# A change to a kernel

A Trainium2 kernel in raw Bass. Each change is traced through the code before it is run; then its result is given, and at the end why.

## The inputs

From the reference program:

~~~python
kernel_name = 'mk_flamingo_gated_d1_seqx_r4_7100e9'
~~~

The reference program's inputs, by name, type and shape:

~~~text
x: float32 [32, 112, 256]
ctx_1024: float32 [32, 375, 256]
g_xattn: float32 [1]
g_ffn: float32 [1]
L0_xattn_wq: float32 [256, 256]
L0_xattn_bq: float32 [256]
L0_xattn_wk: float32 [256, 256]
L0_xattn_bk: float32 [256]
L0_xattn_wv: float32 [256, 256]
L0_xattn_bv: float32 [256]
L0_xattn_wo: float32 [256, 256]
L0_xattn_bo: float32 [256]
L0_ffn_router_w: float32 [256, 8]
L0_ffn_w1: float32 [256, 1024]
L0_ffn_b1: float32 [1024]
L0_ffn_w2: float32 [1024, 256]
L0_ffn_b2: float32 [256]
~~~

## The kernel

This version passes the check below. Parts that the changes do not touch are left out, as marked.

~~~python
from contextlib import ExitStack
import concourse.bass as bass
from concourse import mybir
F32 = mybir.dt.float32
F32R = mybir.dt.float32r
ALU = mybir.AluOpType
ACT = mybir.ActivationFunctionType
AX = mybir.AxisListType
NB, SQ, D = 32, 112, 256
SK = 375
SKP = SK + 1
NH, DH = 16, 16
NPAIR = NH // 2
FF, NE = 1024, 8
GB = 2
NG = NB // GB
TOK = GB * SQ
DC = D // 128
FC = FF // 128
KC, KN = 3, SK // 3
SCALE = float(DH) ** -0.5
EPS = 1e-5
# ... lines 23 to 31 stand in the diff
        word, _, late = word.replace("-", "+-").partition("+")
        name, _, i = word.partition(".")
# ... lines 34 to 81 stand in the diff
    plan, last, kept = {}, 1, {}
    for k in range(FIRST, LAST + 1):
        for stage in order_of(k):
            op, i, late = stage
# ... lines 86 to 95 left out
BANKS = bank_plan()
class At:
    def __init__(self, it, k):
# ... lines 99 to 104 stand in the diff
        self.order = order_of(k)
        self.exists = not isinstance(it, int) or 0 <= k < NB
    def shift(self, d):
        return At(self.it, self.k + d)
    def count(self, per, off=0):
# ... lines 110 to 115 stand in the diff
    for s, v in waits:
        if past(v):
            engine.wait_ge(s, v)
            engine.sem_inc(passed, 1)
def build(nc, x, ctxT, g_xattn, g_ffn, wq, bq, wk, bk, wv, bv, wo, bo, wr, w1, b1, w2, b2, out):
    with ExitStack() as ctx:
        def sb(name, shape, dt=F32):
            return ctx.enter_context(nc.sbuf_tensor(name, shape, dt))
        def ps(name):
            return ctx.enter_context(nc.psum_tensor(name, [128, 512], F32))
        def sem(name):
            return ctx.enter_context(nc.semaphore(name))
# ... lines 128 to 134 stand in the diff
        W2 = [sb("W2_HI", [128, FC, D], F32R), sb("W2_LO", [128, FC, D], F32R)]
        BQ = sb("BQ", [128, DC])
# ... lines 137 to 140 left out
        B2 = sb("B2", [SQ, D])
        GATE = sb("GATE", [128, 2])
        TG = sb("TG", [128, 2])
        IDENT = sb("IDENT", [128, 128])
# ... lines 145 to 152 left out
        XN = sb("XN", [SQ, GB, D])
        XT = [sb("XT_HI", [128, DC, TOK], F32R), sb("XT_LO", [128, DC, TOK], F32R)]
        QHI = sb("QHI", [128, DC, TOK], F32R)
        QLO = sb("QLO", [128, DC, TOK], F32R)
        QS = sb("QS", [128, 2, 2, NPAIR, TOK], F32R)
# ... lines 158 to 164 stand in the diff
        PROBS = sb("PROBS", [128, KC * NH * SQ])
# ... lines 166 to 172 stand in the diff
        VE2 = sb("VE2", [SQ, GB])
        RSTD2 = sb("RSTD2", [SQ, GB])
        HG = sb("HG", [128, HR, TOK])
        HT = [sb("HT_HI", [128, FC, TOK], F32R), sb("HT_LO", [128, FC, TOK], F32R)]
# ... lines 177 to 184 left out
        WT = sb("WT", [SQ, GB])
        QD = nc.dram_tensor("q_parts", (2, 2, 64, DC * TOK), F32, kind="Internal").ap()
        S_BANK = [ps("S0"), ps("S1")]
        T_BANK = [ps("T0"), ps("T1")]
        P_BANK = [ps("P0"), ps("P1")]
        OT = ps("OT")
        TR = ps("TR")
        sp_passed = sem("sp_passed")
        dve_passed = sem("dve_passed")
        pool_passed = sem("pool_passed")
        wk_loaded = sem("wk_loaded")
# ... lines 196 to 201 stand in the diff
        wr_split = sem("wr_split")
        w_split = sem("w_split")
        bias_loaded = sem("bias_loaded")
        proj_loaded = sem("proj_loaded")
        rest_loaded = sem("rest_loaded")
# ... lines 207 to 228 left out
        xthi_done = sem("xthi_done")
        xtlo_done = sem("xtlo_done")
# ... lines 231 to 243 left out
        s_ready = sem("s_ready")
        max_done = sem("max_done")
        mt_ready = sem("mt_ready")
        mhi_done = sem("mhi_done")
        mlo_done = sem("mlo_done")
# ... lines 249 to 251 left out
        pv_done = sem("pv_done")
        au_done = sem("au_done")
        ot_turned = sem("ot_turned")
# ... lines 255 to 260 stand in the diff
        stats2_done = sem("stats2_done")
        mv2_done = sem("mv2_done")
# ... lines 263 to 266 left out
        x2thi_done = sem("x2thi_done")
        x2tlo_done = sem("x2tlo_done")
# ... lines 269 to 274 left out
        lg_ready = sem("lg_ready")
# ... lines 276 to 279 left out
        zr_done = sem("zr_done")
        pr_done = sem("pr_done")
# ... lines 282 to 297 stand in the diff
        THIRD = NH * SQ
# ... lines 299 to 304 stand in the diff
            c = slice(2 * (i - 4), 2 * (i - 3))
            return (w2[c.start * 128:c.stop * 128].rearrange("(c p) n -> p c n", p=128),
                    W_IN.rearrange("p (c n) -> p c n", c=2), W2[0][:, c, :], W2[1][:, c, :])
        def head(h):
            return 2 * NPAIR // DC * (h // 2 % DC) + 2 * (h // 2 // DC) + h % 2
        def move_k(engine, b, high):
            for p in (0, 2, 1, 3):
                slots = KS[32 if high else 0:96 if high else 32, b.ring, DC * p:DC * (p + 1), :]
                part = (KHI if high else KLO)[32 * p:32 * p + 32, :, :].rearrange("p c n -> p (c n)").bitcast(F32)
                if high:
                    part = part.unsqueeze(1).to_broadcast([32, 2, DC * SKP])
                engine.dma_start(slots.rearrange("p c n -> p (c n)").bitcast(F32),
                                 part).then_inc(khi_moved if high else klo_moved, 16)
        SPLIT = {"wk": (WK_IN, WK, wk_loaded, wk_split), "wq": (WQ_IN, WQ, wq_loaded, wq_split),
# ... lines 319 to 325 left out
        def _(sp):
            def load(dst, src, loaded):
                sp.dma_start(dst, src).then_inc(loaded, 16)
# ... lines 329 to 336 left out
            def step(now):
                for op, i, late in now.order:
                    b = now.shift(-late)
                    nxt, nn, n4 = b.shift(1), b.shift(2), b.shift(4)
                    prv, ng, pg = b.shift(-1), b.shift(GB), b.shift(-LAG)
                    if op == "ld":
# ... lines 343 to 359 left out
                        if i == 7:
                            load(X[:, 1, :, :], x[GB:2 * GB].rearrange("j q d -> q j d"), x_loaded[1])
                    if op == "lw":
# ... lines 363 to 379 stand in the diff
                        sp.dma_start(QS[96:97, prv.gpar, :, :, cols].bitcast(F32), MHI[:, :].bitcast(F32)).then_inc(m_loaded, 16)
                        held(sp, sp_passed, (mlo_done, prv.count(1, 1)))
                        sp.dma_start(QS[97:98, prv.gpar, :, :, cols].bitcast(F32), MLO[:, :].bitcast(F32)).then_inc(m_loaded, 16)
# ... lines 383 to 395 left out
                    if op == "cl" and n4.exists:
                        src = ctxT[n4.k:n4.k + 1].rearrange("o p (c n) -> (o p) c n", c=DC)
# ... lines 398 to 408 left out
                    if op == "xl" and b.exists and b.shift(2 * GB).exists:
                        src = x[at(b.group(GB, 2 * GB), GB)].rearrange("j q d -> q j d")
# ... lines 411 to 419 left out
        def _(pool):
# ... lines 421 to 426 left out
            def step(now):
                for op, i, late in now.order:
# ... lines 429 to 487 left out
                    if op == "l1" and ng.exists:
                        held(pool, pool_passed, (mv1_done, ng.group(GB, GB)))
                        if ng.k == 0:
                            pool.wait_ge(mhalf_done, 1)
                        rstd(MV1[:, :], VE1, RSTD1, ve1_done, rstd1_done, ng.group(1, 1))
# ... lines 493 to 506 stand in the diff
                        pool.tensor_tensor(X[:, nxt.gquad, :, :], X[:, nxt.gquad, :, :],
                                           BO[:, :].unsqueeze(1).to_broadcast([SQ, GB, D]), ALU.add).then_inc(xb_done, 1)
                        latest[0] = (xb_done, nxt.group(1, 1))
            run(pool, step)
        @block.scalar
        def _(act):
            def step(now):
                for stage in now.order:
                    op, i, late = stage
# ... lines 516 to 529 stand in the diff
                            act.wait_ge(st_ready, nn.count(12, -36))
                        act.wait_ge(khi_done if i == 0 else klo_done, nn.count(2, 2))
                        move_k(act, nn, i == 0)
                    if op == "cx":
                        act.wait_ge(ct_loaded, 16)
                        act.activation(CT[0][:, 0, :, 0:SK], CTRAW[:, :, :], ACT.Copy).then_inc(ct_hi_done, 1)
# ... lines 536 to 538 left out
                    if op == "mt" and prv.exists:
# ... lines 540 to 546 stand in the diff
                        act.wait_ge(k_ready, nn.count(2, i + 1))
                        if past(nn.count(64)):
                            act.wait_ge(khi_moved, nn.count(64))
                        act.activation(KHI[:, i, :], bank[:, 0:SKP], ACT.Identity,
# ... lines 551 to 559 stand in the diff
                        act.wait_ge(q_ready, ng.group(DC, i + 1))
                        if past(ng.group(32)):
                            act.wait_ge(qhi_stored, ng.group(32))
# ... lines 563 to 574 left out
                    if op == "au" and prv.exists:
# ... lines 576 to 578 left out
                        act.activation(AU[:, :], OT[:, 0:4 * SQ], ACT.Copy).then_inc(au_done, 1)
                    if op == "n2" and pp2.exists:
# ... lines 581 to 591 stand in the diff
                            free = (i - HR) // 2 + 1
                            act.wait_ge(*((odd_split, free) if (i - HR) % 2 else (htlo_done, pg.group(FC, free))))
# ... lines 594 to 600 stand in the diff
                    if op == "rx" and pg.exists:
# ... lines 602 to 605 left out
        def _(dve):
            def step(now):
                for stage in now.order:
                    op, i, late = stage
# ... lines 610 to 616 stand in the diff
                    if op == "zq":
                        dve.memset(QS[:, 0, 1, :, :].bitcast(F32), 0.0).then_inc(qs_high_zeroed, 1)
                    if op == "zo":
                        dve.memset(OT[:, :], 0.0).then_inc(ot_zeroed, 1)
                    if op in SPLIT and op in LOW_ON_DVE:
                        raw_in, parts, _, split = SPLIT[op]
# ... lines 623 to 631 left out
                    if op == "wr":
# ... lines 633 to 635 left out
                        dve.tensor_tensor(WR2[:, :, 1, :], WR[:, :, :], WR2[:, :, 0, :].bitcast(F32),
                                          ALU.subtract).then_inc(wr_split, 1)
                    if op == "mt" and prv.exists:
# ... lines 639 to 645 stand in the diff
                        if i == 0 and past(b.count(1, -1)):
                            dve.wait_ge(mt_ready, b.count(1, -1))
# ... lines 648 to 659 left out
                    if op == "q" and ng.exists:
# ... lines 661 to 663 left out
                        if past(ng.group(32)):
                            dve.wait_ge(qlo_stored, ng.group(32))
                        dve.scalar_tensor_tensor(out=QLO[:, i, :], in0=bank[:, 0:TOK],
                                                 scalar=BQ[:, i:i + 1], in1=QHI[:, i, :].bitcast(F32),
# ... lines 668 to 676 stand in the diff
                        turned = TR[0:SQ, 0:512].rearrange("p (s j e) -> p s j e", s=4, j=4)
                        dve.wait_ge(ot_turned, pp2.count(1, 1))
                        dve.reciprocal(RINV[:, :, :], turned[:, :, :, DH]).then_inc(rinv_done, 1)
                        dve.wait_ge(rinv_done, pp2.count(1, 1))
                        if past(pp2.count(1)):
                            dve.wait_ge(an_turned, pp2.count(1))
# ... lines 683 to 688 stand in the diff
                        if pp2.j == 0 and past(pp2.group(16, -16)):
                            dve.wait_ge(out_stored, pp2.group(16, -16))
                        x1 = X1[:, pp2.gpar, pp2.j, :]
# ... lines 692 to 707 left out
                    if op == "xn" and ng.exists:
                        dve.wait_ge(rstd1_done, ng.group(1, 1))
                        for t in range(GB):
                            dve.tensor_scalar(XN[:, t, :], X[:, ng.gquad, t, :], MV1[:, t, 0:1], RSTD1[:, t:t + 1],
                                              ALU.subtract, ALU.mult).then_inc(xn_done, 1)
                    if op in ("xt", "x2t"):
# ... lines 714 to 720 stand in the diff
                        for t in range(GB):
                            dve.tensor_scalar(XN[:, t, :], X1[:, lg.gpar, t, :], MV2[:, lg.gpar, t, 0:1],
                                              RSTD2[:, t:t + 1], ALU.subtract, ALU.mult).then_inc(x2n_done, 1)
# ... lines 724 to 734 left out
                    if op == "rw" and pg.exists:
# ... lines 736 to 753 left out
                        if i == 5:
                            dve.wait_ge(zr_done, pg.group(4, 4))
                            dve.tensor_tensor(WN[:, :, :], PR[:, :, :],
                                              ZR[:, 3, :].unsqueeze(2).to_broadcast([SQ, GB, 2]),
                                              ALU.mult).then_inc(wn_done, 1)
                        if i == 6:
                            dve.wait_ge(wn_done, n)
                            dve.tensor_reduce(WS[:, :], WN[:, :, :], AX.X, ALU.add).then_inc(ws_done, 1)
# ... lines 762 to 775 stand in the diff
                            dve.wait_ge(dn_ready, pg.group(GB))
# ... lines 777 to 790 left out
        def _(pe):
            last = {0: [], 1: [], "TR": []}
            def take(bank, read_sem, value):
                for s, n in last[bank]:
                    pe.wait_ge(s, n)
                last[bank] = [(read_sem, value)]
            def exact(out, lhs, rhs, chunks=range(DC), first=0, last=DC - 1):
                for c in chunks:
                    for n, (a, w) in enumerate(((0, 0), (0, 1), (1, 0))):
                        mm = pe.matmul(out, lhs(a, c), rhs(w, c), start=(c == first and n == 0),
                                       stop=(c == last and n == 2))
                return mm
            def step(now):
                for stage in now.order:
                    op, i, late = stage
                    b = now.shift(-late)
                    nn, prv, pp2 = b.shift(2), b.shift(-1), b.shift(-2)
# ... lines 808 to 816 stand in the diff
                                pe.wait_ge(qs_low_zeroed, 1)
                                pe.wait_ge(qs_high_zeroed, 1)
                            if b.k == GB:
                                pe.wait_ge(qs_next_zeroed, 1)
                            pe.wait_ge(khi_moved, b.count(64, 64))
                            pe.wait_ge(klo_moved, b.count(64, 64))
                            pe.wait_ge(qs_loaded, b.group(QS_LOADS * 16, QS_LOADS * 16))
                        if past(b.count(16, i - 1)):
                            pe.wait_ge(max_done, b.count(16, i - 1))
                        pe.matmul(S_BANK[i % 2][0:SQ, 0:SKP], QS[0:96, b.gpar, i % 2, i // 2, b.j * SQ:(b.j + 1) * SQ],
                                  KS[0:96, b.ring, i // 2, :], start=True, stop=True).then_inc(s_ready, 1)
                    if op == "st" and prv.exists:
                        pp, k = i // KC, i % KC
# ... lines 830 to 835 left out
                        for r in range(2):
                            pair = 2 * pp + r
                            mm = pe.matmul(T_BANK[i % 2][0:KN, r * 2 * SQ:(r + 1) * 2 * SQ],
# ... lines 839 to 842 left out
                    if op == "pv" and prv.exists:
# ... lines 844 to 850 left out
                        pe.wait_ge(exp_done, prv.count(12, KC * (i + 1)))
                        for k in range(KC):
# ... lines 853 to 859 stand in the diff
                        take("TR", an_done, pp2.count(1, 1))
                        pe.wait_ge(au_done, pp2.count(1, 1))
                        for s in range(4):
                            mm = pe.transpose(TR[0:SQ, s * 128:(s + 1) * 128], AU[:, s * SQ:(s + 1) * SQ],
# ... lines 864 to 873 stand in the diff
                    if op == "wo" and pp2.exists:
# ... lines 875 to 885 stand in the diff
                            pe.wait_ge(wk_split, 2)
                            pe.wait_ge(pads_zeroed, 2)
                        if i == 0:
                            pe.wait_ge(ct_lo_done, nn.count(1, 1))
                        exact(P_BANK[p][:, 0:SKP], lambda part, c: WK[part][:, c, i * 128:(i + 1) * 128],
                              lambda part, c: CT[part][:, nn.par, c, :]).then_inc(k_ready, 1)
                    if op == "v" and nn.exists:
# ... lines 893 to 895 left out
                        if i == 0:
                            pe.wait_ge(ct_lo_done, nn.count(1, 1))
# ... lines 898 to 910 stand in the diff
                        take(p, qlo_done, ng.group(DC, i + 1))
                        if b.k == -GB:
                            pe.wait_ge(wq_split, 2)
                        pe.wait_ge(xtlo_done, ng.group(1, 1))
# ... lines 915 to 931 stand in the diff
                    if op == "rt" and pg.exists:
                        take("TR", lg_done, pg.group(1, 1))
                        if pg.k == 0:
                            pe.wait_ge(wr_split, 2)
                        for t in range(GB):
                            for n, (kc, part) in enumerate((kc, part) for kc in range(DC) for part in XT):
                                mm = pe.matmul(TR[0:SQ, t * 2 * NE:(t + 1) * 2 * NE],
                                               part[:, kc, t * SQ:(t + 1) * SQ],
                                               WR2[:, kc, :, :].rearrange("p h e -> p (h e)"),
                                               start=(n == 0), stop=(n == 2 * DC - 1))
                        mm.then_inc(lg_ready, 1)
# ... lines 943 to 956 stand in the diff
                        mm = exact(P_BANK[p][0:SQ, 0:D], lambda part, c: HT[part][:, c, i * SQ:(i + 1) * SQ],
                                   lambda part, c: W2[part][:, c, :],
                                   range(0, FC // 2) if op == "dh" else range(FC // 2, FC), last=FC - 1)
# ... lines 960 to 998 left out
~~~

## The check

Each version is built for the chip and then run in the instruction-level simulator with its race detector on. The run must end, and the outputs must be finite and agree with the reference within bounds. A version can fail by a data race, a semaphore race, a deadlock, NaN or inf, wrong values, a read of memory that it has not written, or a refusal by the build. The simulator fills memory that was never written with NaN and refuses most reads of bytes that still belong to an earlier tile.

## Change 1, to the kernel above

~~~diff
--- before.py
+++ after.py
@@ -23,9 +23,11 @@
 LAG = 4
 LAST_PAIR = NB - GB
 RING = 4
+VRING = 3
 VW = DH + 1
 HR = 3
 W_PART = 512
+WO_PART = 2
 def stages(text):
     out = []
     for word in text.split():
@@ -34,48 +36,44 @@
         out.append((name, int(i or 0), int(late or 0)))
     return out
 ORDER = [stages(text) for text in (
-    """st.5+1 dh.0+2 s.11+1 n2+1 dn.0+2 st.6+1 wo+1 x2n+2 st.7+1 s.12+1 st.8+1 dh.1+2 st.9+1 dn.1+2 kd.0+1
-       x2t s.13+1 st.10+1 s.14+1 kd.1+1 ql+1 k.0 k.1 s.15+1 st.11+1 lo.0 rt pv.0+1 pv.1+1 xn rx rw.0 rw.1
-       pv.2+1 mt cl+1 pv.3+1 rw.2 rw.3 s.0 up.0 m s.1 up.1 s.2 up.2 lo.1 s.3 au+1 up.3 s.4 up.4 lo.2 s.5
-       kd.0 up.5 s.6 lo.3 lo.4 up.6 s.7 xl n1 ct s.8 up.7 s.9 v.2+1 ct-1 st.0 s.10 st.1 kd.1 s.11 rw.4 v.0
-       s.12 lo.5 xt s.13 v.1 cl st.2 s.14 st.3 v.2 lo.6 rw.5 st.4 s.15 ol+1 rw.6 q.0 st.5 s.0-1 st.6 q.1""",
-    """mt st.7+1 s.1 st.8+1 s.2 k.0 st.9+1 st.10+1 s.3 k.1 st.11+1 pv.0+1 pv.1+1 pv.2+1 l1-1 pv.3+1 m s.4
-       au+1 rw.7+1 s.5 st.0 v.0 n2+1 s.6 st.1 s.7 v.1 st.2 st.3 s.8 s.9 n1 wo+1 st.4 s.10 qs+1 lo.7+1 xb+2""")]
+    """n1+1 xt mt pv.0+1 pv.1+1 pv.2+1 pv.3+1 m au+1 n2+1 s.0 s.1 q.0 kd.0+1 kd.1+1 s.2 q.1 s.3 st.0 wo+1 s.4 st.1
+       dh.0+2 s.5 st.2 qs dn.0+2 x2n+2 s.6 st.3 xl dh.1+2 s.7 st.4 dn.1+2 ol+2 s.8 st.5 v.0+1 s.9 st.6 v.1+1
+       s.10 st.7 v.2+1 ct s.11 st.8 cl s.12 k.0 st.9 s.13 k.1 st.10 s.14 st.11 s.15""",
+    """n1+1 x2t+1 mt pv.0+1 pv.1+1 pv.2+1 pv.3+1 m au+1 n2+1 s.0 rt+1 s.1 ql kd.0+1 kd.1+1 up.0+1 lo.0+1 s.2 rx+1
+       up.1+1 lo.1+1 s.3 rw.0+1 up.2+1 lo.2+1 s.4 rw.1+1 wo+1 up.3+1 lo.3+1 s.5 rw.2+1 up.4+1 lo.4+1 s.6 rw.3+1
+       up.5+1 lo.5+1 s.7 rw.4+1 up.6+1 lo.6+1 s.8 rw.5+1 up.7+1 lo.7+1 s.9 rw.6+1 st.0 v.0+1 st.1 rw.7+1 l1-1
+       s.10 st.2 v.1+1 st.3 xn-1 s.11 st.4 v.2+1 ct st.5 cl s.12 st.6 xb+2 st.7 s.13 k.0 st.8 st.9 s.14 k.1
+       st.10 st.11 s.15""")]
 SPECIAL = {k: stages(text) for k, text in (
     (-3, """"""),
-    (-2, """zp zq zr ld.3 zi wk ld.2 zh cx wq l1 xn tg ld.1 wv k.0 k.1 xt ct v.0 bo ka.0 ld.0 l1-2 q.0 ld.5 q.1
-       xn-2 xt-2 ld.4 ld.6 v.1 w.0 v.2"""),
-    (-1, """k.0 l1-3 ct v.0 wl xn-3 lw.0 k.1 q.0-1"""),
-    (0, """s.0 s.1 cl+3 q.1 s.2 zy v.1+1 s.3 s.4 s.5 on+1 s.6 v.2+1 s.7 s.8 k.0 s.9 s.10 k.1 s.11 ld.7 qs+2 v.0
-       s.12 ct xl s.13 v.1 w.1 s.14 s.15 kd.1+2 ql+1 v.2 cl+2 s.0-1"""),
-    (1, """mt zo s.1 s.2 kd.0+2 v.0 zv s.3 s.4 v.1 kd.1+2 ct s.5 xt-1 s.6 st.0 xb+2 on+1 st.1 s.7 cl+2 wr k.0
-       st.2 s.8 qs+1 lw.1 s.9 st.3 k.1 st.4 kd.0+1 s.10 q.0-1 cl+1 st.5 s.11 m q.1-1 s.12 st.6 w.2 lw.2 pv.0
-       ct-1 s.13 st.7 s.14 st.8 s.15 v.2"""),
-    (2, """mt pv.1+1 on+1 s.0 s.1 pv.2+1 s.2 s.3 st.9+1 st.10+1 s.4 s.5 kd.1+2 ql+1 st.11+1 s.6 cl+1 st.0 s.7
-       st.1 s.8 st.2 s.9 pv.3+1 w.3 au+1 s.10 s.11 st.3 v.0 s.12 st.4 s.13 v.1 st.5 s.14 st.6 s.15 k.0 w.4
-       s.0-1"""),
-    (3, """mt kd.1+2 s.1 m+1 st.7+1 k.1+1 lw.3 st.8+1 v.2+1 st.9+1 kd.0+2 s.2 s.3 n1+1 xl+1 pv.0+1 st.10+1
-       st.11+1 s.4 pv.1+1 w.5 st.0 st.1 s.5 s.6 pv.2+1 pv.3+1 n2+1 ct au+1 lw.4 st.2 s.7 s.8 k.0 st.3 st.4
-       cl+1 on+1 n1 k.1 st.5 w.6 s.9 s.10 st.6 pv.0 qs+1 wo+1 s.11 n2 m lw.5 v.0 wo st.7 s.12 st.8 pv.1 s.13
-       st.9 x2n+1 v.1 s.14 kd.0+1 s.15 st.10 kd.1+1 lw.6 v.2 st.11 x2t-1 s.0-1 pv.2 pv.3 w.7"""),
-    (4, """mt lo.0 l1 s.1 up.0 s.2 up.1 rt lo.1 lo.2 ql+1 s.3 up.2 au+1 s.4 up.3 lo.3 up.4 s.5 s.6 k.0 lo.4 k.1
-       s.7 s.8 lw.7 kd.0+1 n1 up.5 up.6 ct s.9 up.7 kd.1+1 s.10 v.0 st.0 xn s.11 st.1 n2 s.12 v.1 st.2 lo.5
-       s.13 rx st.3 s.14 xt xb+3 st.4 xl pv.0 m s.15 st.5 st.6 s.0-1 q.0 q.1 lo.6"""),
-    (5, """mt cl+2 st.7+1 s.1 st.8+1 k.0 s.2 rw.0+1 lo.7+1 st.9+1 st.10+1 rw.1+1 l1-1 rw.2+1 rw.3+1 k.1 s.3 ct
-       st.11+1 kd.0+1 kd.1+1 cl+1 pv.1+1 pv.2+1 pv.3+1 s.4 au+1 v.2+1 s.5 st.0 st.1 s.6 v.0 m s.7 st.2 s.8
-       st.3 rw.4+1 wo+1 st.4 qs+1 n1 rw.5+1 rw.6+1 s.9 xb+2 v.1 rw.7+1 s.10"""),
-    (32, """st.5+1 s.11+1 n2+1 pv.0+1 st.6+1 s.12+1 st.7+1 s.13+1 wo+1 s.14+1 st.8+1 st.9+1 s.15+1 x2n+2 dh.0+2
-       mt pv.1+1 pv.2+1 x2t st.10+1 st.11+1 dn.0+2 rt st.0 st.1 rx dh.1+2 st.2 rw.0 rw.1 rw.2 rw.3 st.3 au+1
-       rw.4 pv.3+1 st.4 st.5 dn.1+2 st.6 rw.5 st.7 pv.0 rw.6 rw.7 lo.0 st.8 st.9 pv.1 st.10 st.11 n1 up.0
-       lo.1 up.1 m pv.2 ol+1 lo.2 pv.3 n2"""),
-    (33, """au+1 up.2+1 lo.3+1 up.3+1 lo.4+1 n1 up.4+1 lo.5+1 wo+1 n2 up.5+1 wo up.6+1 up.7+1 x2n+1 dh.0+1 ol
-       dh.1+1"""),
-    (34, """x2t dn.0+2 lo.6+2 rt dn.1+2 lo.7+2 rx rw.0 up.0 up.1 lo.0 rw.1 lo.1 lo.2 up.2 up.3 lo.3 rw.2 rw.3
-       rw.4 up.4 up.5 lo.4 lo.5 up.6 lo.6 ol-1 rw.5 rw.6 up.7 lo.7 dh.0 rw.7 dh.1 dn.0 dn.1"""),
+    (-2, """zp zq zr ld.3 zi wk ld.2 zh cx wq l1 xn tg ld.1 wv k.0 k.1 xt ct v.0 bo ka.0 ld.0 l1-2 q.0 ld.5 q.1 xn-2
+       ld.4 ld.6 v.1 w.0 v.2"""),
+    (-1, """k.0 ct v.0 wl lw.0 k.1 v.1 v.2"""),
+    (0, """s.0 s.1 cl+3 xt s.2 zy q.0 s.3 s.4 q.1 s.5 on+1 s.6 k.0 s.7 s.8 k.1 s.9 v.0 s.10 ld.7 qs+2 v.1 s.11 kd.1+2
+       ql+1 cl+2 kd.0+1 kd.1+1 ct xl s.12 w.1 s.13 v.2 lw.1 s.14 s.15"""),
+    (1, """mt m zo zv cl+2 kd.0+1 kd.1+1 s.0 s.1 qs s.2 s.3 l1-1 xn-1 ct cl+1 s.4 k.0 s.5 st.0 lw.2 on+1 wr s.6 st.1
+       k.1 st.2 s.7 st.3 st.4 s.8 st.5 w.2 s.9 st.6 lw.3 s.10 st.7 s.11 st.8 xb+2 s.12 st.9 s.13 cl st.10 s.14
+       st.11 s.15 ql"""),
+    (2, """n1+1 xt mt pv.0+1 pv.1+1 pv.2+1 pv.3+1 m au+1 n2+1 s.0 s.1 q.0 kd.0+1 kd.1+1 s.2 q.1 s.3 on+1 st.0 wo+1 s.4
+       st.1 dh.0+2 s.5 w.3 st.2 qs dn.0+2 x2n+2 s.6 lw.4 st.3 xl dh.1+2 s.7 st.4 dn.1+2 ol+2 s.8 st.5 v.0+1 s.9
+       w.4 st.6 v.1+1 s.10 lw.5 st.7 v.2+1 ct s.11 st.8 cl s.12 k.0 st.9 s.13 k.1 st.10 s.14 st.11 s.15"""),
+    (3, """n1+1 x2t+1 mt pv.0+1 pv.1+1 pv.2+1 pv.3+1 m au+1 n2+1 s.0 rt+1 s.1 ql kd.0+1 kd.1+1 up.0+1 lo.0+1 s.2 rx+1
+       up.1+1 lo.1+1 s.3 on+1 rw.0+1 up.2+1 lo.2+1 s.4 rw.1+1 wo+1 up.3+1 lo.3+1 s.5 w.5 rw.2+1 up.4+1 lo.4+1
+       s.6 lw.6 rw.3+1 up.5+1 lo.5+1 s.7 rw.4+1 up.6+1 lo.6+1 s.8 rw.5+1 up.7+1 lo.7+1 s.9 w.6 rw.6+1 st.0 v.0+1
+       st.1 rw.7+1 l1-1 s.10 lw.7 st.2 v.1+1 st.3 xn-1 s.11 st.4 v.2+1 ct st.5 cl s.12 st.6 xb+2 st.7 s.13 k.0
+       st.8 st.9 s.14 k.1 st.10 st.11 s.15"""),
+    (4, """n1+1 xt mt pv.0+1 pv.1+1 pv.2+1 pv.3+1 m au+1 n2+1 s.0 s.1 q.0 kd.0+1 kd.1+1 s.2 q.1 s.3 st.0 wo+1 s.4 st.1
+       dh.0+2 s.5 w.7 st.2 qs dn.0+2 x2n+2 s.6 lw.8 st.3 xl dh.1+2 s.7 st.4 dn.1+2 ol+2 s.8 st.5 v.0+1 s.9 w.8
+       st.6 v.1+1 s.10 st.7 v.2+1 ct s.11 st.8 cl s.12 k.0 st.9 s.13 k.1 st.10 s.14 st.11 s.15"""),
+    (33, """pv.0+1 pv.1+1 pv.2+1 pv.3+1 au+1 x2t+1 n1+1 n2+1 rt+1 up.0+1 lo.0+1 wo+1 n1 rx+1 up.1+1 lo.1+1 rw.0+1 up.2+1
+       lo.2+1 rw.1+1 n2 up.3+1 lo.3+1 rw.2+1 wo up.4+1 lo.4+1 rw.3+1 up.5+1 lo.5+1 x2n+1 rw.4+1 up.6+1 lo.6+1
+       rw.5+1 up.7+1 lo.7+1 rw.6+1 rw.7+1"""),
+    (34, """dh.0+2 dn.0+2 x2t rt rx dh.1+2 dn.1+2 ol+2 rw.0 up.0 up.1 lo.0 rw.1 lo.1 lo.2 up.2 up.3 lo.3 rw.2 rw.3 rw.4
+       up.4 up.5 lo.4 lo.5 up.6 lo.6 rw.5 rw.6 up.7 lo.7 dh.0 rw.7 dh.1 dn.0 dn.1 ol"""),
     (35, """"""),
 )}
 FIRST, LAST = -3, NB + LAG - 1
-BATCH = {"k": 2, "v": 2, "q": GB, "wo": -2, "up": -LAG, "dh": -LAG, "dn": -LAG}
+BATCH = {"k": 2, "v": 2, "q": GB, "xt": GB, "n2": -2, "wo": -2, "x2t": -LAG, "up": -LAG, "dh": -LAG, "dn": -LAG}
 def order_of(k):
     return SPECIAL.get(k, ORDER[k % GB])
 def bank_plan():
@@ -99,6 +97,7 @@
         self.it, self.k = it, k
         self.j = k % GB
         self.ring = k % RING
+        self.vring = k % VRING
         self.par = k % 2
         self.gpar = (k // GB) % 2
         self.gquad = (k // GB) % 4
@@ -110,6 +109,8 @@
         return self.it * (8 * per) + self.k * per + off
     def group(self, per=1, off=0):
         return self.it * (8 // GB * per) + (self.k // GB) * per + off
+def ROUTED(pg):
+    return pg.shift(-GB)
 def past(value):
     return not isinstance(value, int) or value > 0
 def held(engine, passed, *waits):
@@ -128,7 +129,7 @@
         WQ = [sb("WQ_HI", [128, DC, D], F32R), sb("WQ_LO", [128, DC, D], F32R)]
         WK = [sb("WK_HI", [128, DC, D], F32R), sb("WK_LO", [128, DC, D], F32R)]
         WV = [sb("WV_HI", [128, DC, D], F32R), sb("WV_LO", [128, DC, D], F32R)]
-        WO = sb("WO", [128, DC, D])
+        WO = [sb("WO_HI", [128, DC, D], F32R), sb("WO_LO", [128, DC, D], F32R)]
         WR = sb("WR", [128, DC, NE])
         WR2 = sb("WR2", [128, DC, 2, NE], F32R)
         W1 = [sb("W1_HI", [128, DC, FF], F32R), sb("W1_LO", [128, DC, FF], F32R)]
@@ -158,7 +159,7 @@
         KHI = sb("KHI", [128, DC, SKP], F32R)
         KLO = sb("KLO", [128, DC, SKP], F32R)
         KS = sb("KS", [128, RING, NPAIR, SKP], F32R)
-        VA = sb("VA", [KN, RING, KC, NH, VW])
+        VA = sb("VA", [KN, VRING, KC, NH, VW])
         NEGM = sb("NEGM", [SQ, 2, NH])
         MHI = sb("MHI", [NH, SQ], F32R)
         MLO = sb("MLO", [NH, SQ], F32R)
@@ -166,7 +167,7 @@
         AU = sb("AU", [128, 4 * SQ])
         RINV = sb("RINV", [SQ, 4, 4])
         AN = sb("AN", [SQ, 4, 4, DH])
-        ANT = sb("ANT", [128, DC, SQ])
+        ANT = [sb("ANT_HI", [128, DC, SQ], F32R), sb("ANT_LO", [128, DC, SQ], F32R)]
         X1 = sb("X1", [SQ, 2, GB, D])
         BST2 = sb("BST2", [SQ, GB, 6])
         MV2 = sb("MV2", [SQ, 2, GB, 2])
@@ -196,6 +197,7 @@
         wv_loaded = sem("wv_loaded")
         wq_loaded = sem("wq_loaded")
         w_loaded = sem("w_loaded")
+        wo_loaded = sem("wo_loaded")
         wk_split = sem("wk_split")
         wv_split = sem("wv_split")
         wq_split = sem("wq_split")
@@ -255,6 +257,7 @@
         rinv_done = sem("rinv_done")
         an_done = sem("an_done")
         an_turned = sem("an_turned")
+        anthi_done = sem("anthi_done")
         ant_done = sem("ant_done")
         wo_ready = sem("wo_ready")
         x1_done = sem("x1_done")
@@ -282,16 +285,15 @@
         wn_done = sem("wn_done")
         ws_done = sem("ws_done")
         wt_done = sem("wt_done")
-        b2w_done = sem("b2w_done")
         x1b_done = sem("x1b_done")
         dn_ready = sem("dn_ready")
         y_done = sem("y_done")
         out_stored = sem("out_stored")
         QS_LOADS = 3 * 2
         N_PROJ = 1 + 2
-        N_REST = 1 + 2 + 1 + 4
-        TURNED = TR[:, 0:DC * TOK].rearrange("p (c n) -> p c n", c=DC)
-        B2W = XN[:, 0, :]
+        N_REST = 1 + 2 + 1
+        TURNED = [bank[:, 0:DC * TOK].rearrange("p (c n) -> p c n", c=DC) for bank in P_BANK]
+        MT = S_BANK[1][0:NH, SKP + 8:SKP + 8 + SQ]
         PT = PROBS[:, :].rearrange("p (k n) -> p k n", k=KC)
         def raw(first, chunks, width):
             return PROBS[:, first:first + chunks * width].rearrange("p (c n) -> p c n", c=chunks)
@@ -299,6 +301,9 @@
         WK_IN, WV_IN, WQ_IN = raw(0, DC, D), raw(THIRD, DC, D), raw(2 * THIRD, DC, D)
         W_IN = HG[:, :, :].rearrange("p r n -> p (r n)")[:, 0:W_PART]
         def w_part(i):
+            if i == WO_PART:
+                return None, W_IN.rearrange("p (c n) -> p c n", c=DC), WO[0][:, :, :], WO[1][:, :, :]
+            i -= i > WO_PART
             if i < 4:
                 c, n = i % 2, slice(W_PART * (i // 2), W_PART * (i // 2 + 1))
                 return w1[c * 128:(c + 1) * 128, n], W_IN, W1[0][:, c, n], W1[1][:, c, n]
@@ -363,17 +368,19 @@
                         src, raw_in, _, _ = w_part(i)
                         if i:
                             sp.wait_ge(w_split, 2 * i)
-                        load(raw_in, src, w_loaded)
+                        if i == WO_PART:
+                            for r in range(2):
+                                for c in range(DC):
+                                    load(raw_in[64 * r + 32 * c:64 * r + 32 * c + 32, :, :],
+                                         wo[128 * c + 32 * r:128 * c + 32 * r + 96].rearrange(
+                                             "(k r) n -> r k n", r=32)[:, 0:3:2, :], wo_loaded)
+                        else:
+                            load(raw_in, src, w_loaded)
                     if op == "wl":
                         load(B1[:, :], b1, rest_loaded)
                         load(BO[:, :], bo.partition_broadcast(SQ), rest_loaded)
                         load(B2[:, :], b2.partition_broadcast(SQ), rest_loaded)
                         load(WR[:, :, :], wr.rearrange("(c p) n -> p c n", p=128), rest_loaded)
-                        for i in range(2):
-                            for c in range(DC):
-                                load(WO[64 * i + 32 * c:64 * i + 32 * c + 32, :, :],
-                                     wo[128 * c + 32 * i:128 * c + 32 * i + 96].rearrange("(k r) n -> r k n", r=32)[:, 0:3:2, :],
-                                     rest_loaded)
                     if op == "m" and prv.exists:
                         cols = slice(prv.j * SQ, (prv.j + 1) * SQ)
                         held(sp, sp_passed, (mhi_done, prv.count(1, 1)))
@@ -493,14 +500,6 @@
                     if op == "x2n" and lg.exists:
                         held(pool, pool_passed, (mv2_done, lg.group(GB, GB)))
                         rstd(MV2[:, lg.gpar], VE2, RSTD2, ve2_done, rstd2_done, lg.group(1, 1))
-                    if op == "rw" and i == 7 and pg.exists and pg.k != LAST_PAIR:
-                        for t in range(GB):
-                            held(pool, pool_passed, (wt_done, pg.group(1, 1)), (x1b_done, pg.group(GB, t)))
-                            pool.tensor_scalar(B2W, B2[:, :], WT[:, t:t + 1], None, ALU.mult).then_inc(b2w_done, 1)
-                            pool.wait_ge(b2w_done, pg.group(GB, t + 1))
-                            pool.tensor_tensor(X1[:, pg.gpar, t, :], X1[:, pg.gpar, t, :], B2W,
-                                               ALU.add).then_inc(x1b_done, 1)
-                        latest[0] = (x1b_done, pg.group(GB, GB))
                     if op == "xb" and b.shift(1).exists:
                         nxt = b.shift(1)
                         held(pool, pool_passed, (xn_done, nxt.group(GB, GB)))
@@ -516,14 +515,18 @@
                     b = now.shift(-late)
                     nn, prv, pp2 = b.shift(2), b.shift(-1), b.shift(-2)
                     ng, pg = b.shift(GB), b.shift(-LAG)
-                    bank = P_BANK[BANKS.get((now.k, stage), 0)]
+                    p = BANKS.get((now.k, stage), 0)
+                    bank = P_BANK[p]
                     if op in SPLIT:
                         raw_in, parts, loaded, split = SPLIT[op]
                         act.wait_ge(loaded, 16)
                         act.activation(parts[0][:, :, :], raw_in, ACT.Copy).then_inc(split, 1)
                     if op == "w":
                         _, raw_in, high, _ = w_part(i)
-                        act.wait_ge(w_loaded, 16 * (i + 1))
+                        if i == WO_PART:
+                            act.wait_ge(wo_loaded, 64)
+                        else:
+                            act.wait_ge(w_loaded, 16 * (i + (i < WO_PART)))
                         act.activation(high, raw_in, ACT.Copy).then_inc(w_split, 1)
                     if op == "ka" and nn.exists:
                         if past(nn.count(12, -36)):
@@ -540,7 +543,7 @@
                         act.wait_ge(mt_ready, prv.count(1, 1))
                         if past(prv.count(32)):
                             act.wait_ge(m_loaded, prv.count(32))
-                        act.activation(MHI[:, :], TR[0:NH, 0:SQ], ACT.Copy).then_inc(mhi_done, 1)
+                        act.activation(MHI[:, :], MT, ACT.Copy).then_inc(mhi_done, 1)
                     if op == "k" and nn.exists:
                         if nn.k == 0:
                             act.wait_ge(bias_loaded, 32)
@@ -551,9 +554,9 @@
                                        bias=BK[:, i:i + 1]).then_inc(khi_done, 1)
                     if op == "xt" and ng.exists:
                         act.wait_ge(xt_ready, ng.group(1, 1))
-                        if pg.exists:
-                            act.wait_ge(lg_ready, pg.group(1, 1))
-                        act.activation(XT[0][:, :, :], TURNED, ACT.Copy).then_inc(xthi_done, 1)
+                        if ROUTED(pg).exists:
+                            act.wait_ge(lg_ready, ROUTED(pg).group(1, 1))
+                        act.activation(XT[0][:, :, :], TURNED[p], ACT.Copy).then_inc(xthi_done, 1)
                     if op == "q" and ng.exists:
                         if ng.k == 0:
                             act.wait_ge(bias_loaded, 32)
@@ -581,11 +584,11 @@
                         act.wait_ge(an_turned, pp2.count(1, 1))
                         if past(pp2.count(1)):
                             act.wait_ge(wo_ready, pp2.count(1))
-                        act.activation(ANT[:, :, :], TR[:, 0:DC * SQ].rearrange("p (c q) -> p c q", c=DC),
-                                       ACT.Copy).then_inc(ant_done, 1)
+                        act.activation(ANT[0][:, :, :], bank[:, 0:DC * SQ].rearrange("p (c q) -> p c q", c=DC),
+                                       ACT.Copy).then_inc(anthi_done, 1)
                     if op == "x2t" and pg.exists:
                         act.wait_ge(x2t_ready, pg.group(1, 1))
-                        act.activation(XT[0][:, :, :], TURNED, ACT.Copy).then_inc(x2thi_done, 1)
+                        act.activation(XT[0][:, :, :], TURNED[p], ACT.Copy).then_inc(x2thi_done, 1)
                     if op == "up" and pg.exists:
                         act.wait_ge(up_ready, pg.group(FC, i + 1))
                         if pg.k == LAST_PAIR and i >= HR:
@@ -594,7 +597,7 @@
                         elif past(pg.group(FC, i + 1 - HR)):
                             act.wait_ge(htlo_done, pg.group(FC, i + 1 - HR))
                         if pg.k == 0 and i == 0:
-                            act.wait_ge(w_split, 16)
+                            act.wait_ge(w_split, 18)
                             act.wait_ge(rest_loaded, 16 * N_REST)
                         act.activation(HG[:, i % HR, :], bank[:, 0:TOK], ACT.Gelu_apprx_tanh,
                                        bias=B1[:, i:i + 1]).then_inc(gelu_done, 1)
@@ -610,7 +613,8 @@
                     b = now.shift(-late)
                     nn, prv, pp2 = b.shift(2), b.shift(-1), b.shift(-2)
                     ng, lg, pg = b.shift(GB), b.shift(-GB), b.shift(-LAG)
-                    bank = P_BANK[BANKS.get((now.k, stage), 0)]
+                    p = BANKS.get((now.k, stage), 0)
+                    bank = P_BANK[p]
                     if op == "zp":
                         for part in CT:
                             dve.memset(part[:, :, :, SK:SKP].bitcast(F32), 0.0).then_inc(pads_zeroed, 1)
@@ -639,7 +643,7 @@
                         dve.wait_ge(mhi_done, prv.count(1, 1))
                         if past(prv.count(32)):
                             dve.wait_ge(m_loaded, prv.count(32))
-                        dve.tensor_tensor(MLO[:, :], TR[0:NH, 0:SQ], MHI[:, :].bitcast(F32),
+                        dve.tensor_tensor(MLO[:, :], MT, MHI[:, :].bitcast(F32),
                                           ALU.subtract).then_inc(mlo_done, 1)
                     if op == "s" and b.exists:
                         dve.wait_ge(s_ready, b.count(16, i + 1))
@@ -668,9 +672,9 @@
                                                  op0=ALU.add, op1=ALU.subtract).then_inc(qlo_done, 1)
                     if op == "v" and nn.exists:
                         dve.wait_ge(v_ready, nn.count(3, i + 1))
-                        if i == 0 and past(nn.count(4, -12)):
-                            dve.wait_ge(pv_done, nn.count(4, -12))
-                        dve.tensor_tensor(VA[:, nn.ring, i, :, 0:DH],
+                        if i == 0 and past(nn.count(4, -8)):
+                            dve.wait_ge(pv_done, nn.count(4, -8))
+                        dve.tensor_tensor(VA[:, nn.vring, i, :, 0:DH],
                                           bank[0:KN, 0:D].rearrange("p (h d) -> p h d", h=NH),
                                           BV[:, :].rearrange("p (h d) -> p h d", h=NH), ALU.add).then_inc(v_done, 1)
                     if op == "n1" and pp2.exists:
@@ -683,6 +687,10 @@
                         dve.tensor_tensor(AN[:, :, :, :], turned[:, :, :, 0:DH],
                                           RINV[:, :, :].unsqueeze(3).to_broadcast([SQ, 4, 4, DH]),
                                           ALU.mult).then_inc(an_done, 1)
+                    if op == "n2" and pp2.exists:
+                        dve.wait_ge(anthi_done, pp2.count(1, 1))
+                        dve.tensor_tensor(ANT[1][:, :, :], bank[:, 0:DC * SQ].rearrange("p (c q) -> p c q", c=DC),
+                                          ANT[0][:, :, :].bitcast(F32), ALU.subtract).then_inc(ant_done, 1)
                     if op == "wo" and pp2.exists:
                         dve.wait_ge(wo_ready, pp2.count(1, 1))
                         dve.wait_ge(xb_done, pp2.group(1, 1))
@@ -714,7 +722,7 @@
                         g, ready, done = (ng, xthi_done, xtlo_done) if op == "xt" else (pg, x2thi_done, x2tlo_done)
                         if g.exists:
                             dve.wait_ge(ready, g.group(1, 1))
-                            dve.tensor_tensor(XT[1][:, :, :], TURNED, XT[0][:, :, :].bitcast(F32),
+                            dve.tensor_tensor(XT[1][:, :, :], TURNED[p], XT[0][:, :, :].bitcast(F32),
                                               ALU.subtract).then_inc(done, 1)
                     if op == "x2n" and lg.exists:
                         dve.wait_ge(rstd2_done, lg.group(1, 1))
@@ -762,14 +770,13 @@
                         if i == 7:
                             dve.wait_ge(ws_done, n)
                             if past(pg.group(GB)):
-                                dve.wait_ge(x1b_done, pg.group(GB))
+                                dve.wait_ge(y_done, pg.group(GB))
                             dve.tensor_scalar(WT[:, :], WS[:, :], TG[0:SQ, 1:2], None, ALU.mult).then_inc(wt_done, 1)
-                            if pg.k == LAST_PAIR:
-                                dve.wait_ge(wt_done, n)
-                                for t in range(GB):
-                                    rows = X1[:, pg.gpar, t, :]
-                                    dve.scalar_tensor_tensor(out=rows, in0=B2[:, :], scalar=WT[:, t:t + 1], in1=rows,
-                                                             op0=ALU.mult, op1=ALU.add).then_inc(x1b_done, 1)
+                            dve.wait_ge(wt_done, n)
+                            for t in range(GB):
+                                rows = X1[:, pg.gpar, t, :]
+                                dve.scalar_tensor_tensor(out=rows, in0=B2[:, :], scalar=WT[:, t:t + 1], in1=rows,
+                                                         op0=ALU.mult, op1=ALU.add).then_inc(x1b_done, 1)
                     if op == "lo" and pg.k == LAST_PAIR and i % 2:
                         n = i // 2 + 1
                         if i == 1:
@@ -808,9 +815,10 @@
                     ng, pg = b.shift(GB), b.shift(-LAG)
                     p = BANKS.get((now.k, stage), 0)
                     if op == "mt" and prv.exists:
-                        take("TR", mlo_done, prv.count(1, 1))
+                        if past(prv.count(1)):
+                            pe.wait_ge(mlo_done, prv.count(1))
                         pe.wait_ge(max_done, prv.count(16, 16))
-                        pe.transpose(TR[0:NH, 0:SQ], NEGM[:, prv.par, :], IDENT[0:SQ, 0:SQ]).then_inc(mt_ready, 1)
+                        pe.transpose(MT, NEGM[:, prv.par, :], IDENT[0:SQ, 0:SQ]).then_inc(mt_ready, 1)
                     if op == "s" and b.exists:
                         if i == 0:
                             if b.k == 0:
@@ -853,7 +861,7 @@
                             for j in range(4):
                                 h = 4 * i + j
                                 mm = pe.matmul(OT[32 * j:32 * j + VW, i * SQ:(i + 1) * SQ],
-                                               VA[:, prv.ring, k, head(h), :], PT[0:KN, k, h * SQ:(h + 1) * SQ],
+                                               VA[:, prv.vring, k, head(h), :], PT[0:KN, k, h * SQ:(h + 1) * SQ],
                                                start=(k == 0), stop=(k == KC - 1))
                         mm.then_inc(pv_done, 1)
                     if op == "n1" and pp2.exists:
@@ -864,10 +872,10 @@
                                               IDENT[:, :])
                         mm.then_inc(ot_turned, 1)
                     if op == "n2" and pp2.exists:
-                        take("TR", ant_done, pp2.count(1, 1))
+                        take(p, ant_done, pp2.count(1, 1))
                         pe.wait_ge(an_done, pp2.count(1, 1))
                         for c in range(DC):
-                            mm = pe.transpose(TR[:, c * SQ:(c + 1) * SQ],
+                            mm = pe.transpose(P_BANK[p][:, c * SQ:(c + 1) * SQ],
                                               AN[:, 2 * c:2 * c + 2, :, :].rearrange("p s j d -> p (s j d)"),
                                               IDENT[0:SQ, 0:SQ])
                         mm.then_inc(an_turned, 1)
@@ -875,11 +883,9 @@
                         take(p, x1_done, pp2.count(1, 1))
                         pe.wait_ge(ant_done, pp2.count(1, 1))
                         if pp2.k == 0:
-                            pe.wait_ge(rest_loaded, 16 * N_REST)
-                        for c in range(DC):
-                            mm = pe.matmul(P_BANK[p][0:SQ, 0:D], ANT[:, c, :], WO[:, c, :],
-                                           start=(c == 0), stop=(c == DC - 1))
-                        mm.then_inc(wo_ready, 1)
+                            pe.wait_ge(w_split, 2 * WO_PART + 2)
+                        exact(P_BANK[p][0:SQ, 0:D], lambda part, c: ANT[part][:, c, :],
+                              lambda part, c: WO[part][:, c, :]).then_inc(wo_ready, 1)
                     if op == "k" and nn.exists:
                         take(p, klo_done, nn.count(2, i + 1))
                         if nn.k == 0:
@@ -898,13 +904,13 @@
                         exact(P_BANK[p][0:KN, 0:D], lambda part, c: CT[part][:, nn.par, c, i * KN:(i + 1) * KN],
                               lambda part, c: WV[part][:, c, :]).then_inc(v_ready, 1)
                     if op == "xt" and ng.exists:
-                        take("TR", xtlo_done, ng.group(1, 1))
+                        take(p, xtlo_done, ng.group(1, 1))
                         if ng.k == 0:
                             pe.wait_ge(ident_done, 2)
                         pe.wait_ge(xn_done, ng.group(GB, GB))
                         for c in range(DC):
                             for t in range(GB):
-                                mm = pe.transpose(TR[:, c * TOK + t * SQ:c * TOK + (t + 1) * SQ],
+                                mm = pe.transpose(P_BANK[p][:, c * TOK + t * SQ:c * TOK + (t + 1) * SQ],
                                                   XN[:, t, c * 128:(c + 1) * 128], IDENT[0:SQ, 0:SQ])
                         mm.then_inc(xt_ready, 1)
                     if op == "q" and ng.exists:
@@ -915,17 +921,17 @@
                         exact(P_BANK[p][:, 0:TOK], lambda part, c: WQ[part][:, c, i * 128:(i + 1) * 128],
                               lambda part, c: XT[part][:, c, :]).then_inc(q_ready, 1)
                     if op == "x2t" and pg.exists:
-                        take("TR", x2tlo_done, pg.group(1, 1))
+                        take(p, x2tlo_done, pg.group(1, 1))
                         pe.wait_ge(x2n_done, pg.group(GB, GB))
                         for c in range(DC):
                             for t in range(GB):
-                                mm = pe.transpose(TR[:, c * TOK + t * SQ:c * TOK + (t + 1) * SQ],
+                                mm = pe.transpose(P_BANK[p][:, c * TOK + t * SQ:c * TOK + (t + 1) * SQ],
                                                   XN[:, t, c * 128:(c + 1) * 128], IDENT[0:SQ, 0:SQ])
                         mm.then_inc(x2t_ready, 1)
                     if op == "up" and pg.exists:
                         take(p, gelu_done, pg.group(FC, i + 1))
                         if pg.k == 0 and i in (0, FC // 2):
-                            pe.wait_ge(w_split, 4 if i == 0 else 8)
+                            pe.wait_ge(w_split, 4 if i == 0 else 10)
                         pe.wait_ge(x2tlo_done, pg.group(1, 1))
                         exact(P_BANK[p][:, 0:TOK], lambda part, c: W1[part][:, c, i * 128:(i + 1) * 128],
                               lambda part, c: XT[part][:, c, :]).then_inc(up_ready, 1)
@@ -943,14 +949,14 @@
                     if op in ("dh", "dn") and pg.exists:
                         if op == "dh":
                             if pg.k == 0 and i == 0:
-                                pe.wait_ge(w_split, 12)
+                                pe.wait_ge(w_split, 14)
                             take(p, y_done, pg.group(GB, i + 1))
                             if pg.k == LAST_PAIR:
                                 pe.wait_ge(odd_split, FC // 4)
                             pe.wait_ge(htlo_done, pg.group(FC, FC // 4 if pg.k == LAST_PAIR else FC // 2))
                         else:
                             if pg.k == 0 and i == 0:
-                                pe.wait_ge(w_split, 16)
+                                pe.wait_ge(w_split, 18)
                             if pg.k == LAST_PAIR:
                                 pe.wait_ge(odd_split, FC // 2)
                             pe.wait_ge(htlo_done, pg.group(FC, FC // 2 if pg.k == LAST_PAIR else FC))
~~~

### Trace

1. The diff, in order.
- Constants: `VRING = 3`, `WO_PART = 2`.
- `ORDER`, `SPECIAL`: all stage lists rewritten. `BATCH` gains `xt`, `n2`, `x2t`, so these take P banks.
- `At.vring`, `ROUTED(pg)` added.
- `WO` and `ANT` become HI/LO F32R pairs; `VA` shrinks to 3 slots.
- Semaphores: `wo_loaded`, `anthi_done` added, `b2w_done` removed. `N_REST` is 4.
- `TURNED` moves to the P banks, `MT` to `S_BANK[1]` columns 384..495. `B2W` is gone.
- `w_part`, `lw`, `w`: nine parts, part 2 is WO. `wl` loses its WO loads.
- Pool's `rw.7` block is removed; DVE does it for every pair.
- ACT/DVE/PE `mt` use `MT`; PE `mt` waits only on the previous `mlo_done`.
- `n2` splits ANT in two; `wo` uses `exact`. `v`/`pv` use `vring`. The `w_split` thresholds move.

2. Weight parts. SP `lw.i` waits `w_split >= 2*i`. ACT waits `w_loaded` 16 for i=0, 32 for i=1, then `wo_loaded` 64 for i=2, then 48 for i=3 and 128 for i=8. There are eight plain loads, so 128 is right. Each part gives two `w_split` steps. W1's first half is parts 0,1 -> 4; its second half is parts 3,4 -> 10; W2's first half is parts 5,6 -> 14; all -> 18; WO -> 6. These equal the new constants. The WO slices for r=c=1 read rows 160..255, in range, into raw partitions 96..127. Pool's low half of `w` is left out. `rest_loaded` gets four loads, and `N_REST` is 4.

3. VA ring. Item n reuses the slot of n-3, whose `pv` brings `pv_done` to 4(n-2) = 4n-8, the new wait. At iteration 2 `v.0+1` is item 3 and waits 4; `pv.0+1..pv.3+1`, item 0, precede it. At a middle iteration 10 item 11 waits 36, which items 0..8 supply, and `pv+1` there is item 8. At iteration 30 the last item, 31, waits 116, items 0..28. The memsets of VA are left out. Both sides use `vring`.

4. XT and XN. `xt` at even E overwrites XT, last filled by `x2t+1` at E-1 for pair E-6. `ROUTED(pg)` is E-4-2 = E-6, so the `lg_ready` wait covers `rt`; ACT's earlier `up` stages waited `up_ready`. `x2n+2` writes XN after DVE's own `xt`, which waited `xthi_done`, itself behind `xt_ready`. `xn-1` follows DVE's `x2t+1`. Both hazards are closed.

5. B2 on DVE. Could DVE read B2 before the load? DVE's `wr` at iteration 1 waited `rest_loaded, 16 * N_REST`, which orders the load. WT is rewritten after `y_done >= pg.group(GB)`: at iteration 7 pair 2 waits 2, given by pair 0's output stages of iteration 6. At iteration 34 pair 30 waits 30, and pair 28's `dh`/`dn` come earlier in that list. `x1b_done` still rises by GB per pair. `wt_done` is waited before WT is used.

6. ANT. PE transposes into bank p; ACT writes HI and raises `anthi_done`; DVE waits on it, reads the same bank and raises `ant_done`. `take(p, ant_done, ...)` records the last reader. `wo` waits `ant_done` and `w_split >= 6`, and `w.2` runs at iteration 1 before the first `wo+1` at iteration 3. ACT's rewrite of HI waits `wo_ready`, and DVE's LO rewrite follows through `anthi_done`. Closed.

7. Space. WO adds 2048 B and ANT adds 896 B per partition; VA gives back 3*16*17*4 = 3264 B. The total falls.

8. Start-up deadlock. At iteration 1 SP's `m` now comes before `cl+2` (item 3), and `m` waits `mhi_done` and `mlo_done`. Could the engine doing `ct` of iteration 0 sit in front of them? The printed `cx` is on ACT, but the engine of `ct` is left out, so no cycle can be shown. K moves: `k.0` at iteration 0 is item 2 and needs `khi_moved >= 128`; `kd.0+1` for item 1 is in the iteration 0 list. The engine body is left out, and the list contains the supplier.

9. `MT` in `S_BANK[1]`. Writer: `pe.transpose(MT, NEGM...)` after `max_done >= prv.count(16, 16)`. Readers: ACT `act.activation(MHI[:, :], MT, ACT.Copy)`, then DVE `dve.tensor_tensor(MLO[:, :], MT, ...)`. The bytes are columns 384..495; scores use columns 0..375 of the same 2 KiB bank. Overwriting MT itself is guarded: iteration 2's `mt` waits `mlo_done >= 1`.

10. Who keeps a score matmul out of that bank while MT is read? Iteration 1's list is `mt m zo zv cl+2 kd.0+1 kd.1+1 s.0 s.1`. For PE this is the transpose, then s.0, then s.1. s.0 waits `khi_moved`/`klo_moved` 128, `qs_loaded` of group 0 and `max_done >= 15`. s.1 waits `max_done >= 16`, already met before the transpose. Then `pe.matmul(S_BANK[i % 2][0:SQ, 0:SKP], ...)` with i=1 writes `S_BANK[1]`. Nothing on this path waits `mhi_done` or `mlo_done` of this item.

11. Could another wait imply it? The K moves for item 1 were queued by iteration 0's list, before `mt`. `max_done >= 17` would imply `mlo_done`, since DVE's `mt` stands before its s.0, but that first binds s.2, and s.1 goes ahead of it. In a middle even iteration, PE's `pv+1` waits on earlier exps, and `n2+1` waits `an_done` from DVE's `n1+1`, placed before `mt`. Its `take` covers an older use of a P bank. Lines 844-850 of `pv` are left out, but iteration 1 has no `pv`, so its gap rests on printed lines only.

12. Does disjoint data save it? The transpose writes partitions 0..15, the score matmul 0..111; they share quadrant 0 and the bank. The Trainium skill (PSUM page) states that a TensorE write and a ScalarE or VectorE read of one bank and quadrant at once is a collision even on disjoint columns, to be guarded by bank and quadrant. Only one 376-column matmul, s.0, stands between the transpose and s.1. ACT's copy and then DVE's subtract run one after the other behind `mt_ready`, so overlap is likely. The old code kept this data in TR, reserved through `take("TR", mlo_done, ...)`.

13. Remaining: TR now serves `n1` and `rt` only, both through `take`. P banks serve all the other transposes through `take` with DVE as last reader.

14. Weighing. The weight parts, V ring, XT/XN reuse, B2 move and ANT split close on their counts. The start-up cycle cannot be shown. What stays open is s.1's write into `S_BANK[1]` against the MHI/MLO reads of `MT`, first met at iteration 1 and again each iteration. The likely first failure is a PSUM bank conflict; the doubt is whether the detector counts disjoint columns of one bank.

Verdict before the run: it fails with a data race (chance of passing: 36 in 100).

### Result

The version failed with a data race.

~~~text
PsumBankConflict: PSUM bank conflict (core 0): Activation READ(S1) and the earlier PE WRITE(S1) both use PSUM bank 1, partitions 0-31, and nothing orders them: the earlier instruction is PE instruction #141 and engine Activation is only synchronized with PE instructions through #139.
Prior Instruction I-7910 :  PE Matmult wait:S[max_done]>=16 out=[dt.float32@S1_set:[[512, 112], [1, 376]]] in=[dt.float32r@KS_set+3008:[[12032, 96], [1, 376]], dt.float32r@QS_set+1904:[[7168, 96], [1, 112]]] start_tensor_calc=True stop_tensor_calc=True tile_size=(128, 128) tile_position=(0, 0)  update:S[s_ready]++1
Current Instruction I-2424 : ACT Activation wait:S[mt_ready]>=1 out=[dt.float32r@MHI_set:[[112, 16], [1, 112]]] in=[dt.float32@S1_set+384:[[512, 16], [1, 112]], 0, 1, 0] func=ActivationFunctionType.Copy  update:S[mhi_done]++1
~~~

## Trying a fix

Step 10 found it, with steps 9 and 12. The message's PE #141 is iteration 1's s.1 (`max_done` >= 16, S1 columns 0..375); the ACT read at `S1_set+384` is `mt` filling `MHI`, ordered only through #139. s.1 must wait for `mlo_done`, which follows both readers of `MT`.

~~~diff
--- before.py
+++ after.py
@@ -830,4 +830,6 @@
                             pe.wait_ge(klo_moved, b.count(64, 64))
                             pe.wait_ge(qs_loaded, b.group(QS_LOADS * 16, QS_LOADS * 16))
+                        if i == 1 and past(b.count(1)):
+                            pe.wait_ge(mlo_done, b.count(1))
                         if past(b.count(16, i - 1)):
                             pe.wait_ge(max_done, b.count(16, i - 1))
~~~

Item b's s.1 waits for b increments of `mlo_done`, one per earlier item. DVE's subtract follows ACT's copy through `mhi_done`, so both reads of `MT` end before `S_BANK[1]` is rewritten. Every list has `mt` before s.1 and DVE's `mt` before its s.0, so no printed line closes a cycle. No bytes are added. The main doubt is a second fault later in the rewritten orders or in left-out lines, such as the SP and Pool stages. Chance of passing: 72 in 100.

The patched version failed with a data race.

~~~text
RaceCondition: Single-core race (core 0)
READ(XT_HI) without proper synchronization with prior op WRITE(XT_HI) which is Activation instruction #102, but this READ is only synchronized with Activation instructions through #101.
Prior Instruction I-2637 : ACT Activation wait:S[x2t_ready]>=1 out=[dt.float32r@XT_HI_set:[[448, 128], [1, 448]]] in=[dt.float32@P0_set:[[512, 128], [1, 448]], 0, 1, 0] func=ActivationFunctionType.Copy  update:S[x2thi_done]++1
Current Instruction I-8657 :  PE Matmult wait:S[wr_split]>=2 out=[dt.float32@TR_set:[[512, 112], [1, 16]]] in=[dt.float32r@WR2_set:[[32, 128], [1, 16]], dt.float32r@XT_HI_set:[[448, 128], [1, 112]]] start_tensor_calc=True stop_tensor_calc=False tile_size=(128, 128) tile_position=(0, 0) 
~~~

### A second try, on top of the first

The first fault is gone: the run passed s.1 and stopped at one that it hid. The PE read is pair 0's first `rt` matmul (`wr_split` >= 2, `TR` output); ACT instruction #102, `x2t`, filled `XT_HI`, and PE is ordered only through #101. `x2t` used to take TR with `x2tlo_done`, so the next take of TR, by `rt`, waited for that semaphore. The change's `take(p, x2tlo_done, ...)` moved that record to a P bank, and `rt` names no wait for XT. In iteration 5 `up.0+1`, which has the wait, comes after `rt+1`. The repair waits in `rt`; since DVE's subtract follows ACT's copy, `x2tlo_done` covers both parts. The other users print their own waits: `xtlo_done` in `q`, `x2tlo_done` in `up`, `ant_done` in `wo`.

~~~diff
--- before.py
+++ after.py
@@ -940,4 +940,5 @@
                     if op == "rt" and pg.exists:
                         take("TR", lg_done, pg.group(1, 1))
+                        pe.wait_ge(x2tlo_done, pg.group(1, 1))
                         if pg.k == 0:
                             pe.wait_ge(wr_split, 2)
~~~

`x2t` stands before `rt` in every list, for the same pair, and `up` already uses the same count, so the wait can be met and orders both parts of XT. It adds no storage and no printed cycle. The run has now reached iteration 5, past the start-up. What remains is another order that TR once gave by accident, or a fault in the later output stages and the last lists, whose bodies are partly left out. Chance of passing: 73 in 100.

The patched version passed the check.

The run confirms the two waits together, though not on a chip; the second was never run alone. They cure both faults and keep the change, giving up the overlap of s.1 with the reads of `MT` and of `rt` with the XT split. "Every list has `mt` before s.1" is false: iteration 0's has none, and item 0 needs no wait. "the next take of TR, by `rt`" is false for pair 0: iteration 4's old `mt` took TR first.

## Why change 1 failed

The PSUM page of the Trainium skill decides the first fault: engines are kept apart by bank and 32-partition quadrant, also on disjoint columns. Before the change `take("TR", mlo_done, prv.count(1, 1))` made the next TR user wait, and the score matmuls never wrote TR. By that page an overlap on a chip raises PSUM_COLLISION and can give wrong read data, so a chip on which the two overlap is harmed too (not run). The second rule: a read must be ordered after another engine's write of its data, by a wait of its own or through other waits, and a bank's `take` gives that only while the producer uses that bank.

The trace in hindsight. The forecast was right, by the real cause. Steps 10 to 12 decided it; the result settles the doubt about disjoint columns.

Step 13, "P banks serve all the other transposes", is false: the `mt` transpose writes `S_BANK[1]`.

Step 14, "What stays open is s.1's write", is incomplete. The run of the first try showed a second race, `rt`'s read of XT, which the change also brought in; step 4 checked only overwrites. The patched version adds `pe.wait_ge(x2tlo_done, pg.group(1, 1))`.

Step 8's doubt is settled by the patched version: it passed, so no start-up cycle exists.

Step 1 is loose twice: the empty lists of iterations -3 and 35 are unchanged, and PE's `mt` waits on `max_done` as well as on the previous `mlo_done`, as step 9 says.

Steps 2, 3, 8 and 11 touched left-out lines.

To carry over. When a scratch result moves to another PSUM bank, check every access to the new bank by another engine against the writes and reads of the moved result, by bank and quadrant. Also list which waits later users of the old bank got only through its `take`, data reads included.
